# A change to a kernel

A Trainium2 kernel in raw Bass. Each change is traced through the code before it is run; then its result is given, and at the end why.

## The inputs

The reference program's inputs, by name, type and shape:

~~~text
x: float32 [8, 64, 256]
ctx_1024: float32 [8, 256, 256]
mask_BxS_ff1: float32 [8, 64]
mask_BxS2_ik0: int32 [8, 256]
L0_xattn_Ws: float32 [256, 256]
L0_xattn_W: float32 [256, 256]
L0_xattn_w: float32 [256, 1]
L0_xattn_b: float32 [1, 256]
L0_xattn_Wcw: float32 [1, 256]
L0_xattn_bcw: float32 [1]
L0_xattn_Wcb: float32 [1, 256]
L0_xattn_bcb: float32 [1]
L0_attn_W_qkv: float32 [768, 256]
L0_attn_b_qkv: float32 [768]
L0_attn_W_out: float32 [256, 256]
L0_attn_b_out: float32 [256]
L0_ffn_gate_w: float32 [256, 8]
L0_ffn_gate_b: float32 [8]
L0_ffn_w1: float32 [8, 256, 512]
L0_ffn_b1: float32 [8, 512]
L0_ffn_w2: float32 [8, 256, 512]
L0_ffn_b2: float32 [8, 512]
L0_ffn_wg: float32 [8, 512, 512]
L0_ffn_bg: float32 [8, 512]
L0_ffn_w3: float32 [8, 512, 256]
L0_ffn_b3: float32 [8, 256]
L1_xattn_ws_w: float32 [256, 4096]
L1_xattn_sa_wq: float32 [256, 256]
L1_xattn_sa_wk: float32 [256, 256]
L1_xattn_sa_wv: float32 [256, 256]
L1_xattn_qa_q: float32 [64, 256]
L1_xattn_qa_wk: float32 [256, 256]
L1_xattn_qa_wv: float32 [256, 256]
L1_xattn_mn_w: float32 [64, 256]
L1_xattn_hn_w: float32 [64, 256]
L1_attn_Wq: float32 [16, 256, 16]
L1_attn_Wk: float32 [16, 256, 16]
L1_attn_Wv: float32 [16, 256, 16]
L1_attn_gn_weight: float32 [256]
L1_attn_gn_bias: float32 [256]
L1_attn_Wout: float32 [256, 256]
L1_ffn_w_gate: float32 [256, 8]
L1_ffn_w1: float32 [8, 256, 1024]
L1_ffn_b1: float32 [8, 1024]
L1_ffn_w2: float32 [8, 1024, 256]
L1_ffn_b2: float32 [8, 256]
~~~

## The kernel

This version passes the check below. Parts that the changes do not touch are left out, as marked.

~~~python
from contextlib import ExitStack
import numpy as np
import concourse.bass as bass
from concourse import mybir
F32 = mybir.dt.float32
I32 = mybir.dt.int32
U32 = mybir.dt.uint32
ALU = mybir.AluOpType
ACT = mybir.ActivationFunctionType
AX_X = mybir.AxisListType.X
P = 128
B, S, D, T = 8, 64, 256, 256
TOK = B * S
NQ = TOK // P
KT = D // P
H, HD = 16, D // 16
HH = H // KT
STRIDE, WIN = 8, 16
NWIN = T // STRIDE
TPAD = T + STRIDE
# ... lines 21 to 24 left out
NEG = -1e30
NT_ROWS = NT_MAX + 4
LN_EPS, GN_EPS, RMS_EPS = 1e-5, 1e-5, 1.1920929e-07
HEAD = 1
SLOTS = 4
# ... lines 30 to 36 stand in the diff
E0_COLS = dict(w1=KT * F0, w2=KT * F0, wg=4 * F0, w3=4 * D, b1=4, b2=4, bg=4, b3=D)
E1_COLS = dict(w1=KT * F1, w2=8 * D, b1=8, b2=D)
def offsets(cols):
    at, out = 0, {}
    for name, n in cols.items():
        out[name] = (at, n)
        at += n
    return out, at
W_AT, W_N = offsets(W_COLS)
C_AT, C_N = offsets(C_COLS)
V_AT, V_N = offsets(V_COLS)
R_AT, R_N = offsets(R_COLS)
E0_AT, E0_N = offsets(E0_COLS)
E1_AT, E1_N = offsets(E1_COLS)
def perceiver(nc, x_in, ctx_rows, ctx_cols, mask_in, w_in, c_in, v_in, r_in, ws_in, e0_in, e1_in, out):
    with ExitStack() as ctx:
# ... lines 53 to 55 left out
        def sem(name):
            if name not in sems:
                sems[name] = ctx.enter_context(nc.semaphore(name))
            return sems[name]
        bank = [ctx.enter_context(nc.psum_tensor(f"bank{i}", [P, 512], F32)) for i in range(8)]
# ... lines 61 to 67 left out
        def C(name, *dims):
            return _view(c_sb, C_AT[name], dims)
        def V(name, *dims):
            return _view(v_sb, V_AT[name], dims)
# ... lines 72 to 75 left out
        lnT = sb("lnT", [P, KT, TOK])
# ... lines 77 to 84 left out
        arena_a = sb("arena_a", [P, 2 * E0_N + NQ * D])
        hbuf = arena_a[:, 0:4 * 2048].rearrange("p (s g k t) -> p s g k t", s=SLOTS, g=4, k=KT)
        tmp = arena_a[:, 2 * E0_N:2 * E0_N + NQ * D].rearrange("p (q d) -> p q d", q=NQ)
        arena_s = sb("arena_s", [P, 2 * E0_N])
        slot = [arena_s[:, 0:E0_N], arena_s[:, E0_N:2 * E0_N],
                arena_a[:, 0:E0_N], arena_a[:, E0_N:2 * E0_N]]
        arena_b = sb("arena_b", [P, 11264])
        at = [0]
        def carve(n):
            a = at[0]
            at[0] += n
            assert at[0] <= 11264, at[0]
            return arena_b[:, a:a + n]
        ctxT = carve(KT * B * TPAD).rearrange("p (k b t) -> p k b t", k=KT, b=B)
        ctxN = carve((B + 2) * 2 * D).rearrange("p (b h d) -> p b h d", b=B + 2, h=2)
        txs = carve(KT * 2 * T).rearrange("p (k b t) -> p k b t", k=KT, b=2)
        rho = carve(T)
# ... lines 102 to 107 stand in the diff
        oT = carve(KT * TOK).rearrange("p (k t) -> p k t", k=KT)
# ... lines 109 to 114 stand in the diff
        ws_sb = arena_c[:, 0:8 * D].rearrange("p (k d) -> p k d", k=8)
        negm = arena_c[:, 2048:2048 + (NQ + 1) * T].rearrange("p (q t) -> p q t", q=NQ + 1)
        mask_sb = negm[:, 1:, :].bitcast(I32)
        attT = arena_c[:, 3328:3328 + 4 * P].rearrange("p (h b f) -> p h b f", h=2, b=2)
# ... lines 119 to 127 left out
        hmx = sb("hmx", [P, 2, HH])
        hsum = sb("hsum", [P, 2, HH])
        hinv = sb("hinv", [P, 2, HH])
        gstat = sb("gstat", [P, KT, B])
        gvar = sb("gvar", [P, KT, B])
        grs = sb("grs", [P, KT, B])
        gsc = sb("gsc", [P, KT, B])
        ssq = sb("ssq", [P, NQ])
        mmx = sb("mmx", [P, B])
        msum = sb("msum", [P, B])
        ca = [0]
        def carve_c(*dims):
            n = int(np.prod(dims))
# ... lines 141 to 151 stand in the diff
        topf = sb("topf", [P, NQ, 2])
        oh = sb("oh", [P, NQ, 2, E])
        sel = sb("sel", [P, NQ, E])
        ntf = sb("ntf", [P, 3, E])
# ... lines 156 to 164 left out
        xrow = carve_c(D)
        xT = carve_c(KT, P)
        hT = carve_c(8, P)
        zT = carve_c(4, P)
        sT = carve_c(4, P)
        yrow = carve_c(D)
# ... lines 171 to 173 left out
        block = blk_ctx
        def bc(ap, axis, n):
            a = ap.unsqueeze(axis)
            shape = list(a.shape)
# ... lines 178 to 183 stand in the diff
                return _view(slot_of[s], (a, n), dims)
            return view
        E0 = experts(0, slot, E0_AT)
        E1 = experts(1, slot, E1_AT)
        @block.sync
        def _(sp):
            sp.dma_start(x[:], x_in.rearrange("(q p) d -> p q d", p=P)).then_inc(sem("x_in"), 16)
            sp.dma_start(w_sb[:], w_in).then_inc(sem("w_in"), 16)
            for q in range(NQ):
                for k in range(KT):
                    sp.dma_start(ctxT[:, k, 2 * q:2 * q + 2, 0:T], ctx_cols[:, k, 2 * q:2 * q + 2])\
# ... lines 195 to 199 left out
            sp.dma_start(v_sb[:], v_in).then_inc(sem("v_in"), 16)
# ... lines 201 to 204 left out
            for l in range(2):
                for rows in (xg[l], yg[l]):
                    sp.dma_start(rows.rearrange("(n p) d -> p n d", p=P),
                                 bc(zeros[:], 1, NT_ROWS)).then_inc(sem("rows_zero"), 16)
# ... lines 209 to 228 left out
        def _(pool):
            def rsqrt(k, dst, src, n):
                pool.wait_ge(sem("var_ready"), k + 1)
                pool.tensor_tensor(dst, src, mhalf[:, 0:n], ALU.pow).then_inc(sem("rstd_ready"), 1)
            passes = [0]
            def passed():
                passes[0] += 1
                pool.tensor_tensor(token[:], mhalf[:, 0:1], mhalf[:, 0:1], ALU.add).then_inc(sem("passed"), 1)
# ... lines 237 to 240 left out
            pool.memset(ctxT[:, :, :, T:TPAD], 0.0).then_inc(sem("pool_const"), 1)
# ... lines 242 to 245 left out
            with pool.Fori(0, NQ) as p:
                pool.wait_ge(sem("staged"), p * 3 + 3)
                for j in range(32):
                    pool.wait_ge(sem("slot_free"), p * 32 + (j + 1))
                    pool.tensor_tensor(hbuf[:, j % SLOTS, 3], txs[:, :, 1, :],
                                       fts[:, :, 96 + j:97 + j].broadcast_to([P, KT, T]), ALU.add)\
# ... lines 252 to 258 stand in the diff
            pool.memset(vblk[:], 0.0).then_inc(sem("vblk_zero"), 1)
            for i in range(2 * NQ):
# ... lines 261 to 266 stand in the diff
                pool.wait_ge(sem("ln_ready"), 4 * (n_in + 1))
                pool.wait_ge(sem(f"rid{l}"), 1)
                for q in range(NQ):
                    for c in range(2):
# ... lines 271 to 273 left out
            def more_weights(l, e_in, n_cols, next_in, next_cols):
                for e in range(E):
                    s = e % SLOTS
                    end = pool.value_load(meta[0:1, 2, e:e + 1], min_val=1, max_val=NT_MAX)
                    if e + SLOTS < E:
                        pool.wait_ge(sem(f"y_evac{l}"), HEAD + end)
                        passed()
                        pool.dma_start(slot[s][:, 0:n_cols], e_in[e + SLOTS]).then_inc(sem(f"slot{s}_in"), 16)
                    elif next_in is not None:
                        pool.wait_ge(sem(f"y_evac{l}"), HEAD + end)
                        passed()
                        pool.dma_start(slot[s][:, 0:next_cols], next_in[s]).then_inc(sem(f"slot{s}_in"), 16)
# ... lines 286 to 311 left out
        def _(act):
            for name in ("s_done", "h_done", "y_stored0", "y_stored1"):
                act.sem_inc(sem(name), HEAD)
            def lnT_half(k):
                act.wait_ge(sem("tr_ready"), k + 1)
                act.activation(lnT[:, 0, :], bank[0][:], ACT.Copy).then_inc(sem("lnT0_ready"), 1)
# ... lines 318 to 328 left out
            for m in range(KT):
                act.wait_ge(sem("feat_mm"), m + 1)
                act.activation(featT[:, m, :], bank[2 + m][:], ACT.Identity,
                               bias=W("bvec")[:, m:m + 1]).then_inc(sem("feat_ready"), 1)
            def exp_scores(n):
                act.wait_ge(sem("nmax_ready"), n + 1)
                act.activation(rho[:], rho[:], ACT.Exp, bias=nmax[:],
                               accum_out=rsum[:, n:n + 1] if isinstance(n, int) else rsum[:, bass.ds(n, 1)])\
                   .then_inc(sem("att_exp"), 1)
            with act.Fori(0, NQ) as p:
                for j in range(32):
                    if j == 7:
                        exp_scores(p)
                    act.wait_ge(sem("h_filled"), HEAD + p * 32 + (j + 1))
                    act.wait_ge(sem("h_filled3"), HEAD + p * 32 + (j + 1))
# ... lines 344 to 359 stand in the diff
                    _evac_prT(act, sem, prT, bank, i - 1)
# ... lines 361 to 382 stand in the diff
                               accum_out=ssq[:, q:q + 1]).then_inc(sem("mem_sq"), 1)
            def tile0(s, n):
                act.wait_ge(sem("y_mm0"), HEAD + n)
                for m in range(4):
                    act.wait_ge(sem("g_mm"), HEAD + n * 2 + (m // 2 + 1))
                    act.activation(sT[:, m, :], bank[5 + m // 2][:, (m % 2) * P:(m % 2 + 1) * P], ACT.Silu,
                                   bias=E0(s, "bg")[:, m:m + 1]).then_inc(sem("s_done"), 1)
# ... lines 390 to 393 left out
            def tile1(s, n):
                act.wait_ge(sem("y_mm1"), HEAD + n)
                for m in range(8):
                    act.wait_ge(sem("h_mm"), n * 4 + (m // 2 + 1))
                    act.activation(hT[:, m, :], bank[1 + m // 2][:, (m % 2) * P:(m % 2 + 1) * P], ACT.Gelu,
                                   bias=E1(s, "b1")[:, m:m + 1]).then_inc(sem("h_done"), 1)
                store(1, n)
            for s in range(SLOTS):
                act.wait_ge(sem(f"slot{s}_in"), 16)
# ... lines 403 to 408 left out
            for k in range(KT):
                act.wait_ge(sem("k_mm1"), k + 1)
                act.activation(kT[:, k, :], bank[4 + k][:], ACT.Copy).then_inc(sem("kT_ready1"), 1)
            for q in range(NQ):
                for c in range(2):
# ... lines 414 to 416 left out
                    v_ps = bank[6 + q // 2][:, (q % 2) * D:(q % 2 + 1) * D].rearrange("p (g c e) -> p g c e", c=2, e=HD)
                    vz_v = vz[:, q].rearrange("p (g c) (d e) -> p g c d e", c=2, e=HD)
                    act.activation(vz_v[:, :, c, c, :], v_ps[:, :, c, :], ACT.Copy).then_inc(sem("vz_ready"), 1)
            lnT_half(4)
            act.wait_ge(sem("gd_ready1"), 1)
            act.activation(ge[:], gd[:], ACT.Exp).then_inc(sem("ge_ready1"), 1)
            for s in range(SLOTS):
                act.wait_ge(sem(f"slot{s}_in"), 16 * 3)
            ffn_loop(1, tile1)
        @block.tensor
        def _(pe):
# ... lines 428 to 459 left out
            pe.matmul(bank[0][:, 0:T], zeros[:, 0:P], zeros[:], start=True, stop=True).then_inc(sem("rho_open"), 1)
# ... lines 461 to 466 left out
            def attend(n, i):
                h, b2 = i // 2, i % 2
# ... lines 469 to 475 left out
                    ins.then_inc(sem("txth_mm"), 1)
            def pair(p, last):
                for j in range(32):
# ... lines 479 to 501 left out
                    if j >= 16:
                        i, m = j // 2 - 8, j % 2
                        ins = pe.matmul(bank[2 + m][:, 0:D], ws_sb[:, i, m * P:(m + 1) * P],
                                        ctxT[:, i % 2, :, bass.ds(p * 4 + i // 2, NWIN, step=STRIDE)],
# ... lines 506 to 509 left out
                pair(p, False)
            pair(NQ - 1, True)
            for m in range(KT):
                ins = pe.matmul(bank[2 + m][:, 0:D], zeros[:, 0:P], zeros[:], start=False, stop=True)
            ins.then_inc(sem("sm_mm"), 1)
# ... lines 515 to 520 stand in the diff
            pe.wait_ge(sem("v_in"), 16)
# ... lines 522 to 563 stand in the diff
                        ins = pe.matmul(bank[6 + k][32 * g:32 * g + 32, b * S:(b + 1) * S],
# ... lines 565 to 576 stand in the diff
                    for k in range(KT):
                        ins = pe.matmul(bank[2 * l + 4 - 4 * l + q // 2][:, (q % 2) * D:(q % 2 + 1) * D],
                                        oT[:, k, q * P:(q + 1) * P], w[:, k, :], start=(k == 0), stop=(k == KT - 1))
                    ins.then_inc(sem(f"o_mm{l}"), 1)
            out_proj(0, V("wo", KT, D))
            def route(l, k, n):
# ... lines 583 to 585 left out
                g = V(f"gw{l}", KT, E)
                for q in range(NQ):
                    for kt in range(KT):
                        ins = pe.matmul(bank[7][:, q * E:(q + 1) * E], lnT[:, kt, q * P:(q + 1) * P], g[:, kt, :],
                                        start=(kt == 0), stop=(kt == KT - 1))
                ins.then_inc(sem(f"lg_mm{l}"), 1)
                pe.wait_ge(sem(f"sel{l}"), 1)
                ones, tri = C("ones"), C("tri")
                for q in range(NQ):
                    for i in range(q + 1):
                        pe.matmul(bank[7][:, 64 + q * E:64 + (q + 1) * E], ones if i < q else tri, sel[:, i, :],
                                  start=(i == 0), stop=(i == q))
                for i in range(NQ):
# ... lines 599 to 621 stand in the diff
                                   mpr[:, 4 * h:4 * h + 4, :].rearrange("p b n -> p (b n)"), ident)
            ins.then_inc(sem("mp_tr"), 1)
            pe.wait_ge(sem("ptm_ready"), 1)
            pe.wait_ge(sem("qv_ready"), 2)
            for q in range(NQ):
                pe.matmul(bank[2 + q // 2][:, (q % 2) * D:(q % 2 + 1) * D], ptm[:, q, :], qv[:, q // 2, :],
                          start=True, stop=True).then_inc(sem("mem_mm"), 1)
            pe.wait_ge(sem("mem_sq"), NQ)
            pe.matmul(bank[7][:, 192:192 + NQ], C("bmean"), ssq[:], start=True, stop=True).then_inc(sem("mss_mm"), 1)
            def rows_turn(l, n):
                pe.wait_ge(sem(f"row_in{l}"), n * 16 + 16)
                for kt in range(KT):
                    ins = pe.transpose(bank[0][:, kt * P:(kt + 1) * P], xrow[:, kt * P:(kt + 1) * P], ident)
                ins.then_inc(sem(f"row_used{l}"), 1)
            def ffn_loop(l, tile_body):
                pe.wait_ge(sem(f"meta{l}"), 1)
                rows_turn(l, 0)
                with pe.Fori(0, 2) as half:
                    for s in range(SLOTS):
# ... lines 641 to 643 left out
                        with pe.Fori(0, nt) as t:
                            n = first + t
                            pe.wait_ge(sem(f"slot{s}_in"), half * 16 + 16 * (1 + 2 * l))
# ... lines 647 to 689 left out
            pe.matmul(bank[7][:, 192:192 + NQ], C("bmean"), ssq[:], start=True, stop=True).then_inc(sem("hss_mm"), 1)
# ... lines 691 to 703 left out
            def scores1(i):
# ... lines 705 to 714 left out
                ins.then_inc(sem("sc_mm1"), 1)
# ... lines 716 to 748 left out
        def _(dve):
            chained = [0]
            def link(ins):
                chained[0] += 1
                ins.then_inc(sem("dve_chain"), 1)
                dve.wait_ge(sem("dve_chain"), chained[0])
            def layer_norm(k, n, ready=None):
# ... lines 756 to 763 left out
                dve.tensor_scalar(veps[:], mv[:, :, 1], LN_EPS, None, ALU.add).then_inc(sem("var_ready"), 1)
                dve.wait_ge(sem("rstd_ready"), k + 1)
                for q in range(NQ):
                    dve.tensor_scalar(ln[:, q, :], x[:, q, :], mv[:, q, 0:1], rstd[:, q:q + 1], ALU.subtract,
                                      ALU.mult).then_inc(sem("ln_ready"), 1)
            def lnT_half(k):
                dve.wait_ge(sem("tr_ready"), k + 1)
                dve.tensor_copy(lnT[:, 1, :], bank[1][:]).then_inc(sem("lnT1_ready"), 1)
# ... lines 772 to 780 left out
            dve.memset(hmx[:], 0.0).then_inc(sem("slot_free"), SLOTS)
# ... lines 782 to 787 left out
            def max_scores(n):
                dve.wait_ge(sem("rho_evac"), n + 1)
                dve.tensor_reduce(nmax[:], rho[:], AX_X, ALU.max, negate=True).then_inc(sem("nmax_ready"), 1)
# ... lines 791 to 796 left out
            def context_dots(n):
                dve.wait_ge(sem("txth_mm"), n + 1)
                dve.wait_ge(sem("dots_ready"), HEAD + 2 * n)
                for c, w in enumerate(("wcw", "wcb")):
                    d = dots[:, n, c:c + 1] if isinstance(n, int) else dots[:, bass.ds(n, 1), c]
                    dve.tensor_tensor_reduce(out=junk[:, c * D:(c + 1) * D], in0=bank[7][:, 0:D], in1=V(w),
                                             scale=1.0, scalar=0.0, op0=ALU.mult, op1=ALU.add,
                                             accum_out=d).then_inc(sem("dots_ready"), 1)
            with dve.Fori(0, NQ) as p:
# ... lines 806 to 812 left out
                for j in range(32):
# ... lines 814 to 816 left out
                    if j == 12:
                        dve.wait_ge(sem("mask_in"), 16)
                        row = bass.ds(p + 1, 1)
                        dve.tensor_scalar(negm[:, row, :].rearrange("p o t -> p (o t)"),
                                          negm[:, row, :].rearrange("p o t -> p (o t)").bitcast(I32), -NEG, NEG,
                                          ALU.mult, ALU.add).then_inc(sem("negm_ready"), 1)
# ... lines 823 to 826 left out
                    if j == 28:
                        dve.wait_ge(sem("v_in"), 16)
# ... lines 829 to 834 left out
            dve.wait_ge(sem("slot_free"), NQ * 32 + SLOTS)
            masked_scores(slice(NQ, NQ + 1), NQ)
# ... lines 837 to 843 left out
            dve.tensor_tensor(wbpre[:], dots[:, 1:, :], bc(rinv[:], 2, 2), ALU.mult).then_inc(sem("wbpre_ready"), 1)
            dve.wait_ge(sem("wbs_ready"), 2)
            for q in range(NQ):
                ins = dve.scalar_tensor_tensor(out=x[:, q, :], in0=ln[:, q, :], scalar=wbs[:, 0, q:q + 1],
                                               in1=x[:, q, :], op0=ALU.mult, op1=ALU.add)
            link(ins)
            for q in range(NQ):
                dve.tensor_scalar(x[:, q, :], x[:, q, :], wbs[:, 1, q:q + 1], None, ALU.add)\
                   .then_inc(sem("x1_ready"), 1)
# ... lines 853 to 882 stand in the diff
                link(dve.tensor_reduce(hmx[:, i % 2, :], sc, AX_X, ALU.max))
                if i >= 3:
                    dve.wait_ge(sem("pr_tr"), i - 2)
                dve.tensor_tensor(pr[:, i % 3, :].rearrange("p (h m) -> p h m", h=HH), sc,
                                  bc(hmx[:, i % 2, :], 2, S), ALU.subtract).then_inc(sem("sc_shift"), 1)
            def norm0(i):
                dve.wait_ge(sem("sc_exp"), i + 1)
                v = pr[:, i % 3, :].rearrange("p (h m) -> p h m", h=HH)
                link(dve.tensor_reduce(hsum[:, i % 2, :], v, AX_X, ALU.add))
                if i >= 2:
                    dve.wait_ge(sem("sc_norm"), i - 1)
# ... lines 894 to 903 stand in the diff
                    for q in range(NQ):
                        ins = dve.tensor_tensor(x[:, q, :], x[:, q, :], bias, ALU.add)
                    link(ins)
                for q in range(NQ):
                    dve.wait_ge(sem(f"o_mm{l}"), 2 * (q // 2) + 2)
                    ins = dve.tensor_tensor(x[:, q, :], bank[4 - 2 * l + q // 2][:, (q % 2) * D:(q % 2 + 1) * D],
                                            x[:, q, :], ALU.add)
                link(ins)
            add_out(0, V("bo"), 0)
            def route(l, k, n, kt_):
# ... lines 914 to 917 left out
                if l == 0:
                    link(dve.tensor_tensor(lg[:], lg_ps, bc(V("gb0"), 1, NQ), ALU.add))
                else:
                    link(dve.tensor_copy(lg[:], lg_ps))
# ... lines 922 to 927 left out
                dve.tensor_tensor(gd[:], top[:, :, 1], top[:, :, 0], ALU.subtract).then_inc(sem(f"gd_ready{l}"), 1)
# ... lines 929 to 931 left out
                dve.tensor_tensor(sel[:], oh[:, :, 0, :], oh[:, :, 1, :], ALU.add).then_inc(sem(f"sel{l}"), 1)
                dve.wait_ge(sem(f"ge_ready{l}"), 1)
                link(dve.tensor_scalar(gden[:], ge[:], 1.0, None, ALU.add))
                link(dve.reciprocal(gw[:, :, 0], gden[:]))
                link(dve.tensor_tensor(gw[:, :, 1], ge[:], gw[:, :, 0], ALU.mult))
                dve.wait_ge(sem(f"pos_mm{l}"), 1)
                cnt = bank[7][:, 128:128 + E]
                link(dve.tensor_scalar(ntf[:, 0, :], cnt, float(P), 1.0, ALU.is_gt, ALU.add))
                for t in (2, 3):
                    link(dve.scalar_tensor_tensor(out=ntf[:, 0, :], in0=cnt, scalar=float(t * P), in1=ntf[:, 0, :],
                                                  op0=ALU.is_gt, op1=ALU.add))
                link(dve.tensor_tensor_scan(ntf[:, 2, :], C("ones")[:, 0:E], ntf[:, 0, :], 0.0, ALU.mult, ALU.add))
                link(dve.tensor_tensor(ntf[:, 1, :], ntf[:, 2, :], ntf[:, 0, :], ALU.subtract))
                pos = bank[7][:, 64:64 + NQ * E].rearrange("p (q e) -> p q e", q=NQ)
                link(dve.scalar_tensor_tensor(out=rowf[:], in0=bc(ntf[:, 1, :], 1, NQ), scalar=float(P), in1=pos,
                                              op0=ALU.mult, op1=ALU.add))
                link(dve.tensor_tensor(ohr[:], oh[:], bc(rowf[:], 2, 2), ALU.mult))
                link(dve.tensor_reduce(ridf[:], ohr[:], AX_X, ALU.add))
# ... lines 950 to 959 stand in the diff
            dve.tensor_tensor(mpr[:], mpr[:], bc(mmx[:], 2, NWIN), ALU.mult).then_inc(sem("mem_norm"), 1)
            dve.wait_ge(sem("mp_tr"), 1)
            pmask = C("pmask", 2, P)
            for q in range(NQ):
                h = q // 2
                ins = dve.tensor_tensor(ptm[:, q, :], bank[5][:, h * P:(h + 1) * P], pmask[:, q % 2, :], ALU.mult)
            ins.then_inc(sem("ptm_ready"), 1)
            dve.wait_ge(sem("mss_mm"), 1)
            dve.tensor_scalar(veps[:], bank[7][:, 192:192 + NQ], RMS_EPS, None, ALU.add).then_inc(sem("var_ready"), 1)
            dve.wait_ge(sem("rstd_ready"), 4)
            for q in range(NQ):
                ins = dve.scalar_tensor_tensor(out=memn[:, q, :], in0=bank[2 + q // 2][:, (q % 2) * D:(q % 2 + 1) * D],
                                               scalar=rinv[:, q:q + 1], in1=V("mnw"), op0=ALU.mult, op1=ALU.mult)
# ... lines 973 to 977 left out
            def ffn_loop(l, tile_body, b_of):
                dve.wait_ge(sem(f"meta{l}"), 1)
                rows_copy(l, 0)
                with dve.Fori(0, 2) as half:
                    for s in range(SLOTS):
# ... lines 983 to 985 left out
                        with dve.Fori(0, nt) as t:
# ... lines 987 to 991 left out
                            dve.tensor_tensor(yrow[:], bank[7][:, 0:D], b_of(s), ALU.add).then_inc(sem(f"y_evac{l}"), 1)
            def tile0(s, n):
                dve.wait_ge(sem("g_mm"), HEAD + n * 2)
                for m in range(4):
# ... lines 996 to 999 left out
                    dve.scalar_tensor_tensor(out=zT[:, m, :], in0=bank[3 + m % 2][:, 0:P],
                                             scalar=E0(s, "b2")[:, m:m + 1], in1=hT[:, m, :], op0=ALU.add,
                                             op1=ALU.mult).then_inc(sem("z_done"), 1)
# ... lines 1003 to 1015 left out
            for q in range(NQ):
                dve.tensor_tensor(ln[:, q, :], ln[:, q, :], memn[:, q, :], ALU.add).then_inc(sem("h2_ready"), 1)
            dve.wait_ge(sem("hss_mm"), 1)
            dve.tensor_scalar(veps[:], bank[7][:, 192:192 + NQ], RMS_EPS, None, ALU.add).then_inc(sem("var_ready"), 1)
# ... lines 1020 to 1024 left out
            for q in range(NQ):
                dve.tensor_tensor(x[:, q, :], x[:, q, :], tmp[:, q, :], ALU.add).then_inc(sem("x_ready"), 1)
# ... lines 1027 to 1035 left out
            def decay(i):
                k = i // NQ
                dve.wait_ge(sem("sc_mm1"), i + 1)
# ... lines 1039 to 1042 left out
            def evac_o1(k):
                dve.wait_ge(sem("pv_tile1"), NQ * (k + 1))
                for b2 in range(2):
                    dst = oT[:, k, :].rearrange("p (q b s) -> p q b s", q=NQ, b=2)[:, :, b2, :]
# ... lines 1047 to 1057 left out
            dve.tensor_reduce(gstat[:].rearrange("p k b -> p (k b)"), o4, AX_X, ALU.add).then_inc(sem("gsum_ready"), 1)
# ... lines 1059 to 1062 left out
            dve.tensor_reduce(gstat[:].rearrange("p k b -> p (k b)"), sq, AX_X, ALU.add).then_inc(sem("gsum_ready"), 1)
# ... lines 1064 to 1085 left out
def _evac_prT(act, sem, prT, bank, i):
# ... lines 1087 to 1089 left out
    act.activation(prT[:, i % 2, :], bank[0][:], ACT.Copy).then_inc(sem("prT_ready"), 1)
# ... lines 1091 to 1101 left out
def layout(i):
    def rows(w):
        k = w.shape[0] // P
        return w.reshape(k, P, -1).transpose(1, 0, 2).reshape(P, -1)
    def col(v):
        return v.reshape(-1, P).T
    def wide(v):
        return np.broadcast_to(v.reshape(1, -1), (P, v.size))
# ... lines 1110 to 1113 left out
    l, m = np.arange(S)[None, :], np.arange(S)[:, None]
    gam = np.array([1.0 - 2.0 ** (-5 - (8 * h) // H) for h in range(H)], np.float32)
    power = np.where(l >= m, gam[:, None, None] ** np.maximum(l - m, 0).astype(np.float32), 0).astype(np.float32)
    power = power * np.float32(HD ** -0.5)
    decay = np.tile(power.transpose(1, 0, 2).reshape(S, -1), (2, 1))
    f = np.float32
    consts = dict(
        tri=(ar[:, None] < ar[None, :]).astype(f), ones=np.ones((P, P), f),
        gmean=(ar[:, None] // HD == ar[None, :] // HD).astype(f) / f(HD * S),
        bmean=(ar[:, None] // S == ar[None, :] // S).astype(f) / f(S * D),
        pmask=np.concatenate([(ar[:, None] // NWIN == 2 * c + ar[None, :] // S).astype(f) for c in range(2)], 1),
        hmask=(ar[:, None] // HD == np.arange(HH)[None, :]).astype(f), decay=decay.astype(f),
        iota=np.tile(np.arange(E, dtype=f), (P, 1)))
    w = dict(Ws=rows(i["L0_xattn_Ws"]), W=rows(i["L0_xattn_W"]), wvec=col(i["L0_xattn_w"]), bvec=col(i["L0_xattn_b"]),
# ... lines 1128 to 1136 stand in the diff
        gnw=col(i["L1_attn_gn_weight"]), gnb=col(i["L1_attn_gn_bias"]))
    r = dict(rq=heads(i["L1_attn_Wq"]), rk=heads(i["L1_attn_Wk"]), rv=heads(i["L1_attn_Wv"]),
             ro=rows(i["L1_attn_Wout"]))
    def erows(a):
        return np.stack([rows(a[e]) for e in range(E)])
    def ecol(a):
        return np.stack([col(a[e]) for e in range(E)])
    def ewide(a):
        return np.stack([wide(a[e]) for e in range(E)])
    e0 = dict(w1=erows(i["L0_ffn_w1"]), w2=erows(i["L0_ffn_w2"]), wg=erows(i["L0_ffn_wg"]), w3=erows(i["L0_ffn_w3"]),
              b1=ecol(i["L0_ffn_b1"]), b2=ecol(i["L0_ffn_b2"]), bg=ecol(i["L0_ffn_bg"]), b3=ewide(i["L0_ffn_b3"]))
    e1 = dict(w1=erows(i["L1_ffn_w1"]), w2=erows(i["L1_ffn_w2"]), b1=ecol(i["L1_ffn_b1"]), b2=ewide(i["L1_ffn_b2"]))
    c = i["ctx_1024"]
    ws = i["L1_xattn_ws_w"].T.reshape(NQ, 8, P, D).transpose(0, 2, 1, 3)
    mask = np.repeat(i["mask_BxS2_ik0"], S, axis=0).reshape(NQ, P, T).transpose(1, 0, 2)
    return dict(
        x_in=np.ascontiguousarray(i["x"].reshape(TOK, D)),
# ... lines 1154 to 1157 left out
~~~

## The check

Each version is built for the chip and then run in the instruction-level simulator with its race detector on. The run must end, and the outputs must be finite and agree with the reference within bounds. A version can fail by a data race, a semaphore race, a deadlock, NaN or inf, wrong values, a read of memory that it has not written, or a refusal by the build. The simulator fills memory that was never written with NaN and refuses most reads of bytes that still belong to an earlier tile.

## Change 1, to the kernel above

~~~diff
--- before.py
+++ after.py
@@ -30,7 +30,7 @@
 W_COLS = dict(W=KT * D, Ws=KT * D, wvec=KT, bvec=KT, ident=P)
 C_COLS = dict(tri=P, ones=P, gmean=P, bmean=P, pmask=2 * P, hmask=HH, decay=KT * HH * S,
               iota=E)
-V_COLS = dict(qkv=KT * 3 * D, wo=KT * D, bqk=4, wcw=D, wcb=D, bcw=1, bcb=1, bv=D, bo=D,
+V_COLS = dict(qkv=KT * 3 * D, wo=KT * D, bqkv=6, wcw=D, wcb=D, bcw=1, bcb=1, bo=D,
               gw0=KT * E, gb0=E, gw1=KT * E, qawk=KT * D, qawv=KT * D, qaq=KT * P, mnw=D, hnw=D,
               gnw=KT, gnb=KT)
 R_COLS = dict(rq=KT * D, rk=KT * D, rv=KT * D, ro=KT * D)
@@ -102,6 +102,7 @@
         fts = carve(KT * P).rearrange("p (k f) -> p k f", k=KT)
         at[0] = 0
         blk = carve(HH * TOK).rearrange("p (h t) -> p h t", h=HH)
+        blks = [blk, slot[3][:, 0:HH * TOK].rearrange("p (h t) -> p h t", h=HH)]
         vblk = carve(B * D).rearrange("p (b g c e) -> p b g c e", b=B, g=H // 2, c=2)
         qT = carve(KT * TOK).rearrange("p (k t) -> p k t", k=KT)
         kT = carve(KT * TOK).rearrange("p (k t) -> p k t", k=KT)
@@ -109,6 +110,11 @@
         at[0] = HH * TOK
         vz = carve(NQ * H * 32).rearrange("p (q h e) -> p q h e", q=NQ, h=H)
         assert NQ * H * 32 <= B * D
+        at[0] = HH * TOK + B * D + 3 * KT * TOK
+        smT = carve(KT * B * NWIN).rearrange("p (k n) -> p k n", k=KT)
+        qkT = carve(KT * B * NWIN).rearrange("p (k n) -> p k n", k=KT)
+        qv = carve(2 * D).rearrange("p (h d) -> p h d", h=2)
+        mpr = carve(B * NWIN).rearrange("p (b n) -> p b n", b=B)
         arena_c = sb("arena_c", [P, 5120])
         pr = arena_c[:, 0:3 * 512].rearrange("p (s n) -> p s n", s=3)
         prT = arena_c[:, 3 * 512:5 * 512].rearrange("p (s n) -> p s n", s=2)
@@ -141,11 +147,7 @@
             a = ca[0]
             ca[0] += n
             return _view(arena_c, (a, n), dims if len(dims) > 1 else ())
-        smT = carve_c(KT, B * NWIN)
-        qkT = carve_c(KT, B * NWIN)
-        mpr = carve_c(B, NWIN)
         ptm = carve_c(NQ, P)
-        qv = carve_c(2, D)
         lg = sb("lg", [P, NQ, E])
         top = sb("top", [P, NQ, 8])
         topi = sb("topi", [P, NQ, 8], U32)
@@ -178,6 +180,7 @@
             shape[axis] = n
             return a.broadcast_to(shape)
         SC = (4, 5, 1)
+        VB = (0, 2, 3, 1)
         def experts(l, slot_of, at_of):
             def view(s, name, *dims):
                 a, n = at_of[name]
@@ -252,7 +255,7 @@
                         .then_inc(sem("h_filled3"), 1)
             pool.wait_ge(sem("slot_free"), SLOTS + NQ * 32)
             pool.wait_ge(sem("staged"), 3 * NQ)
-            for s in range(SLOTS):
+            for s in range(3):
                 pool.dma_start(slot[s][:, 0:E0_N], e0_in[s]).then_inc(sem(f"slot{s}_in"), 16)
             rsqrt(1, rstd[:], veps[:], NQ)
             pool.wait_ge(sem("x1_ready"), NQ)
@@ -261,6 +264,8 @@
                 pool.wait_ge(sem("sc_inv"), i + 1)
                 v = pr[:, i % 3, :].rearrange("p (h m) -> p h m", h=HH)
                 pool.tensor_tensor(v, v, bc(hinv[:, i % 2, :], 2, S), ALU.mult).then_inc(sem("sc_norm"), 1)
+            pool.wait_ge(sem("sc_mm0"), 2 * NQ)
+            pool.dma_start(slot[3][:, 0:E0_N], e0_in[3]).then_inc(sem("slot3_in"), 16)
             def route(l, k, n_in):
                 rsqrt(k, rstd[:], veps[:], NQ)
                 pool.wait_ge(sem("rows_zero"), 64)
@@ -344,16 +349,42 @@
                     hj = hbuf[:, j % SLOTS].rearrange("p g k t -> p (g k t)")
                     act.activation(hj, hj, ACT.Tanh).then_inc(sem("h_tanh"), 1)
             exp_scores(NQ)
+            for m in range(KT):
+                act.wait_ge(sem("sm_mm"), 1)
+                act.activation(smT[:, m, :], bank[2 + m][:, 0:D], ACT.Copy).then_inc(sem("smT_ready"), 1)
             act.wait_ge(sem("v_in"), 16)
             act.wait_ge(sem("wbpre_ready"), 1)
             for c, b_ in enumerate(("bcw", "bcb")):
                 act.activation(wbs[:, c, :], wbpre[:, :, c], ACT.Tanh, bias=V(b_)).then_inc(sem("wbs_ready"), 1)
+            for m in range(KT):
+                act.wait_ge(sem("qk_mm"), m + 1)
+                act.activation(qkT[:, m, :], bank[4 + m][:, 0:D], ACT.Copy).then_inc(sem("qkT_ready"), 1)
+            for h in range(2):
+                act.wait_ge(sem("qv_mm"), 2)
+                act.activation(qv[:, h, :], bank[3][:, h * D:(h + 1) * D], ACT.Copy).then_inc(sem("qv_ready"), 1)
             lnT_half(1)
             for k in range(KT):
                 act.wait_ge(sem("k_mm0"), k + 1)
                 act.activation(kT[:, k, :], bank[4 + k][:], ACT.Identity,
-                               bias=V("bqk")[:, 2 + k:3 + k]).then_inc(sem("kT_ready0"), 1)
+                               bias=V("bqkv")[:, 2 + k:3 + k]).then_inc(sem("kT_ready0"), 1)
+            act.wait_ge(sem("mem_shift"), 1)
+            m2 = mpr[:].rearrange("p b n -> p (b n)")
+            act.activation(m2, m2, ACT.Exp, scale=1.0 / 16.0).then_inc(sem("mem_exp"), 1)
+            def values_evac(q):
+                act.wait_ge(sem("v_mm0"), q + 1)
+                if q == 0:
+                    act.wait_ge(sem("vblk_zero"), 1)
+                v_ps = bank[VB[q]][:].rearrange("p (b g c e) -> p b g c e", b=2, g=HH, c=2)
+                for c in range(2):
+                    r = slice(64 * c, 64 * c + 64)
+                    act.activation(vblk[r, 2 * q:2 * q + 2, :, c, :], v_ps[r, :, :, c, :], ACT.Copy)\
+                       .then_inc(sem("vblk_ready"), 1)
+            values_evac(0)
+            values_evac(1)
             for i in range(2 * NQ):
+                if i == 1:
+                    values_evac(2)
+                    values_evac(3)
                 act.wait_ge(sem("sc_shift"), i + 1)
                 act.activation(pr[:, i % 3, :], pr[:, i % 3, :], ACT.Exp).then_inc(sem("sc_exp"), 1)
                 if i >= 1:
@@ -361,22 +392,11 @@
             _evac_prT(act, sem, prT, bank, 2 * NQ - 1)
             for k in range(KT):
                 act.wait_ge(sem("pv_tile0"), NQ * (k + 1))
-                act.activation(oT[:, k, :], bank[6 + k][:], ACT.Copy).then_inc(sem("oT_ready0"), 1)
+                act.activation(oT[:, k, :], bank[6 + k][:], ACT.Identity, bias=V("bqkv")[:, 4 + k:5 + k])\
+                   .then_inc(sem("oT_ready0"), 1)
             lnT_half(2)
             act.wait_ge(sem("gd_ready0"), 1)
             act.activation(ge[:], gd[:], ACT.Exp).then_inc(sem("ge_ready0"), 1)
-            for m in range(KT):
-                act.wait_ge(sem("sm_mm"), 1)
-                act.activation(smT[:, m, :], bank[2 + m][:, 0:D], ACT.Copy).then_inc(sem("smT_ready"), 1)
-            for m in range(KT):
-                act.wait_ge(sem("qk_mm"), m + 1)
-                act.activation(qkT[:, m, :], bank[4 + m][:, 0:D], ACT.Copy).then_inc(sem("qkT_ready"), 1)
-            for h in range(2):
-                act.wait_ge(sem("qv_mm"), 2)
-                act.activation(qv[:, h, :], bank[6][:, h * D:(h + 1) * D], ACT.Copy).then_inc(sem("qv_ready"), 1)
-            act.wait_ge(sem("mem_shift"), 1)
-            m2 = mpr[:].rearrange("p b n -> p (b n)")
-            act.activation(m2, m2, ACT.Exp, scale=1.0 / 16.0).then_inc(sem("mem_exp"), 1)
             for q in range(NQ):
                 act.wait_ge(sem("mem_mm"), 2 * (q // 2) + 2)
                 act.activation(tmp[:, q, :], bank[2 + q // 2][:, (q % 2) * D:(q % 2 + 1) * D], ACT.Square,
@@ -515,6 +535,24 @@
             turn_att(NQ)
             for i in range(4):
                 attend(NQ, i)
+            qawk, qawv, qaq = V("qawk", KT, D), V("qawv", KT, D), V("qaq", KT, P)
+            pe.wait_ge(sem("v_in"), 16)
+            pe.wait_ge(sem("smT_ready"), 2)
+            for m in range(KT):
+                for kt in range(KT):
+                    ins = pe.matmul(bank[4 + m][:, 0:D], qawk[:, kt, m * P:(m + 1) * P], smT[:, kt, :],
+                                    start=(kt == 0), stop=(kt == KT - 1))
+                ins.then_inc(sem("qk_mm"), 1)
+            for h in range(2):
+                for kt in range(KT):
+                    ins = pe.matmul(bank[3][:, h * D:(h + 1) * D], smT[:, kt, h * P:(h + 1) * P], qawv[:, kt, :],
+                                    start=(kt == 0), stop=(kt == KT - 1))
+                ins.then_inc(sem("qv_mm"), 1)
+            pe.wait_ge(sem("qkT_ready"), 2)
+            for kt in range(KT):
+                ins = pe.matmul(bank[2][:, 0:D], qaq[:, kt, :], qkT[:, kt, :],
+                                start=(kt == 0), stop=(kt == KT - 1))
+            ins.then_inc(sem("ms_mm"), 1)
             ln_transpose(1, 1)
             for half in ("lnT0_ready", "lnT1_ready"):
                 pe.wait_ge(sem(half), 2)
@@ -522,42 +560,51 @@
             qkv = V("qkv", KT, 3 * D)
             for k in range(KT):
                 project(bank[4 + k][:], qkv, D + k * P).then_inc(sem("k_mm0"), 1)
-            for k in range(KT):
                 project(bank[6 + k][:], qkv, k * P).then_inc(sem("q_mm0"), 1)
-            for b in range(B):
-                if b >= 4:
-                    pe.wait_ge(sem("vblk_ready"), 4 * (b // 2 - 1))
-                for kt in range(KT):
-                    for c in range(2):
-                        ins = pe.matmul(bank[b % 4 // 2][64 * c:64 * c + 64, (b % 2) * D:(b % 2 + 1) * D],
-                                        lnT[:, kt, b * S:(b + 1) * S], qkv[:, kt, 2 * D:3 * D],
-                                        start=(kt == 0), stop=(kt == KT - 1))
+            def values_proj(q):
+                if q == 1:
+                    pe.wait_ge(sem("mem_shift"), 1)
+                if q == 2:
+                    pe.wait_ge(sem("qv_ready"), 2)
+                for b2 in range(2):
+                    b = 2 * q + b2
+                    for kt in range(KT):
+                        for c in range(2):
+                            ins = pe.matmul(bank[VB[q]][64 * c:64 * c + 64, b2 * D:(b2 + 1) * D],
+                                            lnT[:, kt, b * S:(b + 1) * S], qkv[:, kt, 2 * D:3 * D],
+                                            start=(kt == 0), stop=(kt == KT - 1))
                 ins.then_inc(sem("v_mm0"), 1)
             def scores0(i):
                 k, q = i // NQ, i % NQ
                 if q == 0:
-                    pe.wait_ge(sem("qT_ready0"), 2)
+                    pe.wait_ge(sem("qT_ready0"), k + 1)
                     pe.wait_ge(sem("blk_ready0"), k + 1)
+                if i == 1:
+                    pe.wait_ge(sem("kT_ready0"), 2)
+                if i == 2:
+                    pe.wait_ge(sem("vblk_ready"), 2 * NQ)
                 if i >= 3:
                     pe.wait_ge(sem("sc_shift"), i - 2)
-                if i == 2:
-                    pe.wait_ge(sem("vblk_ready"), 2 * B)
                 for b2 in range(2):
                     b = 2 * q + b2
                     ins = pe.matmul(bank[SC[i % 3]][64 * b2:64 * b2 + 64, :], qT[:, k, b * S:(b + 1) * S],
-                                    blk[:, :, b * S:(b + 1) * S], start=True, stop=True)
+                                    blks[k][:, :, b * S:(b + 1) * S], start=True, stop=True)
                 ins.then_inc(sem("sc_mm0"), 1)
-            def values0(i):
-                k, q = i // NQ, i % NQ
+            def turn0(i):
                 pe.wait_ge(sem("sc_norm"), i + 1)
-                if i >= 1:
+                if i == 0:
+                    pe.wait_ge(sem("vblk_ready"), 2)
+                else:
                     pe.wait_ge(sem("prT_ready"), i)
-                if i == 0:
-                    pe.wait_ge(sem("vblk_ready"), 2 * B)
                 for g in range(4):
                     ins = pe.transpose(bank[0][:, g * P:(g + 1) * P], pr[:, i % 3, g * P:(g + 1) * P], ident)
                 ins.then_inc(sem("pr_tr"), 1)
+            def values0(i):
+                k, q = i // NQ, i % NQ
                 pe.wait_ge(sem("prT_ready"), i + 1)
+                if i == 0:
+                    pe.wait_ge(sem("qT_ready0"), 2)
+                    pe.wait_ge(sem("vblk_ready"), 2 * NQ)
                 for b2 in range(2):
                     b = 2 * q + b2
                     for g in range(4):
@@ -565,12 +612,19 @@
                                         vblk[:, b, 4 * k + g].rearrange("p c e -> p (c e)"),
                                         prT[:, i % 2, g * P + b2 * S:g * P + (b2 + 1) * S], start=True, stop=True)
                 ins.then_inc(sem("pv_tile0"), 1)
+            values_proj(0)
             scores0(0)
+            values_proj(1)
             scores0(1)
+            values_proj(2)
+            values_proj(3)
             for i in range(2 * NQ):
                 if i + 2 < 2 * NQ:
                     scores0(i + 2)
-                values0(i)
+                turn0(i)
+                if i >= 1:
+                    values0(i - 1)
+            values0(2 * NQ - 1)
             def out_proj(l, w):
                 pe.wait_ge(sem(f"oT_ready{l}"), 2)
                 for q in range(NQ):
@@ -599,23 +653,6 @@
                     ins = pe.matmul(bank[7][:, 128:128 + E], ones, sel[:, i, :], start=(i == 0), stop=(i == NQ - 1))
                 ins.then_inc(sem(f"pos_mm{l}"), 1)
             route(0, 2, 2)
-            qawk, qawv, qaq = V("qawk", KT, D), V("qawv", KT, D), V("qaq", KT, P)
-            pe.wait_ge(sem("smT_ready"), 2)
-            for m in range(KT):
-                for kt in range(KT):
-                    ins = pe.matmul(bank[4 + m][:, 0:D], qawk[:, kt, m * P:(m + 1) * P], smT[:, kt, :],
-                                    start=(kt == 0), stop=(kt == KT - 1))
-                ins.then_inc(sem("qk_mm"), 1)
-            for h in range(2):
-                for kt in range(KT):
-                    ins = pe.matmul(bank[6][:, h * D:(h + 1) * D], smT[:, kt, h * P:(h + 1) * P], qawv[:, kt, :],
-                                    start=(kt == 0), stop=(kt == KT - 1))
-                ins.then_inc(sem("qv_mm"), 1)
-            pe.wait_ge(sem("qkT_ready"), 2)
-            for kt in range(KT):
-                ins = pe.matmul(bank[4][:, 0:D], qaq[:, kt, :], qkT[:, kt, :],
-                                start=(kt == 0), stop=(kt == KT - 1))
-            ins.then_inc(sem("ms_mm"), 1)
             pe.wait_ge(sem("mem_norm"), 1)
             for h in range(2):
                 ins = pe.transpose(bank[5][:, h * P:(h + 1) * P],
@@ -853,30 +890,26 @@
             dve.wait_ge(sem("x1_ready"), NQ)
             layer_norm(1, 1)
             lnT_half(1)
+            dve.wait_ge(sem("ms_mm"), 1)
+            ms = bank[2][:, 0:D].rearrange("p (b n) -> p b n", b=B)
+            link(dve.tensor_reduce(mmx[:], ms, AX_X, ALU.max))
+            dve.tensor_tensor(mpr[:], ms, bc(mmx[:], 2, NWIN), ALU.subtract).then_inc(sem("mem_shift"), 1)
             def masked(l, srcT):
                 def one(k):
-                    if k:
-                        dve.wait_ge(sem(f"sc_mm{l}"), NQ)
+                    dst = blks[k] if l == 0 else blk
+                    if k and l == 1:
+                        dve.wait_ge(sem("sc_mm1"), NQ)
                     for h in range(HH):
-                        ins = dve.tensor_scalar(blk[:, h, :], srcT[:, k, :], C("hmask")[:, h:h + 1], None, ALU.mult)
+                        ins = dve.tensor_scalar(dst[:, h, :], srcT[:, k, :], C("hmask")[:, h:h + 1], None, ALU.mult)
                     ins.then_inc(sem(f"blk_ready{l}"), 1)
                 return one
-            dve.wait_ge(sem("kT_ready0"), 2)
+            dve.wait_ge(sem("kT_ready0"), 1)
             mask0 = masked(0, kT)
             mask0(0)
             for k in range(KT):
                 dve.wait_ge(sem("q_mm0"), k + 1)
-                dve.tensor_scalar(qT[:, k, :], bank[6 + k][:], V("bqk")[:, k:k + 1], float(HD) ** -0.5, ALU.add,
+                dve.tensor_scalar(qT[:, k, :], bank[6 + k][:], V("bqkv")[:, k:k + 1], float(HD) ** -0.5, ALU.add,
                                   ALU.mult).then_inc(sem("qT_ready0"), 1)
-            dve.wait_ge(sem("vblk_zero"), 1)
-            bv = V("bv").rearrange("p (g c e) -> p g c e", g=HH, c=2)
-            for b in range(B):
-                dve.wait_ge(sem("v_mm0"), 2 * (b // 2) + 2)
-                v_ps = bank[b % 4 // 2][:, (b % 2) * D:(b % 2 + 1) * D].rearrange("p (g c e) -> p g c e", g=HH, c=2)
-                for c in range(2):
-                    r = slice(64 * c, 64 * c + 64)
-                    dve.tensor_tensor(vblk[r, b, :, c, :], v_ps[r, :, c, :], bv[r, :, c, :], ALU.add)\
-                       .then_inc(sem("vblk_ready"), 1)
             def shift0(i):
                 dve.wait_ge(sem("sc_mm0"), i + 1)
                 sc = bank[SC[i % 3]][:].rearrange("p (h m) -> p h m", h=HH)
@@ -894,10 +927,11 @@
                 dve.reciprocal(hinv[:, i % 2, :], hsum[:, i % 2, :]).then_inc(sem("sc_inv"), 1)
             shift0(0)
             for i in range(1, 2 * NQ):
-                if i == NQ:
-                    mask0(1)
                 shift0(i)
                 norm0(i - 1)
+                if i == 1:
+                    dve.wait_ge(sem("kT_ready0"), 2)
+                    mask0(1)
             norm0(2 * NQ - 1)
             def add_out(l, bias, n):
                 if bias is not None:
@@ -950,10 +984,6 @@
                 dve.tensor_copy(rid[:], ridf[:].rearrange("p q k -> p (q k)")).then_inc(sem(f"rid{l}"), 1)
                 dve.tensor_copy(meta[:], ntf[:]).then_inc(sem(f"meta{l}"), 1)
             route(0, 2, 2, 2)
-            dve.wait_ge(sem("ms_mm"), 1)
-            ms = bank[4][:, 0:D].rearrange("p (b n) -> p b n", b=B)
-            link(dve.tensor_reduce(mmx[:], ms, AX_X, ALU.max))
-            dve.tensor_tensor(mpr[:], ms, bc(mmx[:], 2, NWIN), ALU.subtract).then_inc(sem("mem_shift"), 1)
             dve.wait_ge(sem("mem_exp"), 1)
             link(dve.tensor_reduce(msum[:], mpr[:], AX_X, ALU.add))
             link(dve.reciprocal(mmx[:], msum[:]))
@@ -1128,9 +1158,9 @@
              ident=np.eye(P, dtype=f))
     heads = lambda a: rows(a.transpose(1, 0, 2).reshape(D, D))
     v = dict(
-        qkv=rows(i["L0_attn_W_qkv"].T), wo=rows(i["L0_attn_W_out"].T), bqk=col(i["L0_attn_b_qkv"][0:2 * D]),
+        qkv=rows(i["L0_attn_W_qkv"].T), wo=rows(i["L0_attn_W_out"].T), bqkv=col(i["L0_attn_b_qkv"]),
         wcw=wide(i["L0_xattn_Wcw"]), wcb=wide(i["L0_xattn_Wcb"]), bcw=wide(i["L0_xattn_bcw"]),
-        bcb=wide(i["L0_xattn_bcb"]), bv=wide(i["L0_attn_b_qkv"][2 * D:]), bo=wide(i["L0_attn_b_out"]),
+        bcb=wide(i["L0_xattn_bcb"]), bo=wide(i["L0_attn_b_out"]),
         gw0=rows(i["L0_ffn_gate_w"]), gb0=wide(i["L0_ffn_gate_b"]), gw1=rows(i["L1_ffn_w_gate"]),
         qawk=rows(i["L1_xattn_qa_wk"].T), qawv=rows(i["L1_xattn_qa_wv"].T), qaq=rows(np.tile(i["L1_xattn_qa_q"].T, (1, 2))),
         mnw=np.tile(i["L1_xattn_mn_w"], (2, 1)), hnw=np.tile(i["L1_xattn_hn_w"], (2, 1)),
~~~

### Trace

1. Hunks in order.
 - V columns: `bqk` and `bv` become `bqkv=6`.
 - `blks` adds a second masked buffer in `slot[3]`.
 - `smT, qkT, qv, mpr` move from `arena_c` to `arena_b`, and later `carve_c` tiles slide down.
 - `VB=(0,2,3,1)` names the value banks.
 - Pool loads three slots, then slot 3 after `sc_mm0`.
 - ACT takes the smT, qkT, qv and mem_exp work early, plus value evacuation; the bias moves to `oT`.
 - PE moves the memory matmuls before `ln_transpose(1, 1)`. Banks become 4, 5, 3, 2, and the attention loop splits into turn0 and values0.
 - DVE moves the ms reduce and both masks.
 - Host packing follows the new columns.

2. Space in `arena_b`, in fp32 columns. blk takes 8*512 = 4096, vblk 2048, and qT, kT, oT 1024 each, ending at 9216. Then smT is 9216..9728, qkT 9728..10240, qv 10240..10752 and mpr 10752..11008. The limit is 11264, so the assert holds.

3. Those columns under the earlier names. ctxT is 2*8*264 = 4224. ctxN is 10*2*256 = 5120, so 4224..9344. txs is 9344..10368, rho 10368..10624, fts 10624..10880. So smT covers the last 128 columns of ctxN (9216..9344) and part of txs. Do the last readers of each finish before the new writes?

4. txs: its readers produce hbuf entries. ACT waits for `h_filled` and `h_filled3` through the 32nd j of the last pair before its last Tanh, and the smT copy follows on ACT. The txs readers visible here are therefore finished.

5. ctxN: batch b starts at 4224+512*b, and half h adds 256. Batch 9, half 1 is 9088..9344. smT[:,0,0:128] is exactly the last 128 columns of it.

6. Who reads batch 9? `attend(n, i)` has `h, b2 = i // 2, i % 2`. Its operand line is left out, but the layout fixes much. `dots[:, 1:, :]` is used and row 0 dropped, `mask_sb = negm[:, 1:, :]`, and ctxN has B+2 batches. So turn n handles pair n-1 with two leading dummy batches. Turn NQ = 4 then needs batches 8 and 9, and i = 3 reads batch 9, half 1, over D columns. These are real context rows feeding bank 7.

7. Order of that read against the smT write. PE issues `sm_mm`, then `turn_att(NQ)`, then the four `attend(NQ, i)`. ACT does `exp_scores(NQ)`, then `act.wait_ge(sem("sm_mm"), 1)`, then writes smT[:,0,:]. `sm_mm` is raised before the attend matmuls, and the exp is an input of that turn, not its result. Could ACT evacuate attT in between? No such line stands between `exp_scores(NQ)` and the copy.

8. Could another wait close it? The old order put `act.wait_ge(sem("wbpre_ready"), 1)` ahead of smT. That follows `context_dots(NQ)`, which waits for `txth_mm`. Now the wbpre wait comes after the smT copies, and DVE's `txth_mm` wait orders nothing on ACT. By the Trainium skill's architecture page, engines have independent streams joined only through semaphores. The write is unordered against PE's read of ctxN, and the second smT half (9472..9728) misses ctxN.

9. The remaining new buffers. qkT waits for `qk_mm`, which PE issues after attend; the TensorE page gives matmuls program-order start and completion. qv over rho and fts waits for `qv_mm`, later still. mpr waits for `ms_mm`. These three close by that order.

10. Banks. qv writes bank 3 and qk banks 4/5 after `smT_ready` 2. ms writes bank 2 after `qkT_ready` 2. `values_proj(1)` reuses bank 2 after `mem_shift`, and q=2 uses bank 3 after `qv_ready` 2. Bank 1 for q=3 follows the `lnT1_ready` wait. `k_mm0` reuses 4/5 after `qkT_ready`. Earlier uses of 4/5 by the context turn are in left-out lines.

11. Attention loop. scores0(0), bank 4: `blk_ready0` 1 implies `kT_ready0` 1. scores0(1), bank 5: `kT_ready0` 2. scores0(2), bank 1: `vblk_ready` 8, which is 4 evacuations times 2. ACT reaches evacuations 2 and 3 after exp(0), which needs only scores0(0), and `values_proj(2)` and `(3)` are issued before scores0(2). No cycle here.

12. turn0(0) needs `sc_norm` 1, which Pool raises after `sc_inv` 1 from norm0(0), after shift0(1). turn0(1) needs `prT_ready` 1, which ACT gives at i=1. values0(0) follows it. For i=4, scores0 needs `blk_ready0` 2; DVE gives it at i==1 after norm0(0), with only `kT_ready0` 2 awaited. The last trip, turn0(7), values0(6), values0(7), needs `prT_ready` up to 8, and ACT evacuates index 7 after its loop. The counts meet.

13. `blks[1]` uses 4096 columns of slot 3, partly over hbuf. DVE writes it after `slot_free` NQ*32+SLOTS, and Pool's DMA waits for `sc_mm0` 8, the last reader. The value bias on `oT` is right, since normalised rows sum to one and columns 4 and 5 hold that third of the bias. Early memory work: DVE gives `wbpre_ready` before it waits for `ms_mm`, so ACT can reach qkT.

14. `arena_c` slide: ptm is now 0..512 over pr slot 0, written after `mp_tr`, past all layer-0 attention. The tiles visible after it are used from `meta0` on.

15. Weighing. The attention rework closes, while the early smT copy lands on ctxN's last 128 columns that the final context turn still needs, with no semaphore between. The attend operand is inferred from shapes, which leaves some doubt. The forecast is a data race between ACT's smT write and PE's ctxN read, first met at the end of the context phase.

Verdict before the run: it fails with a data race (chance of passing: 14 in 100).

### Result

The version failed with a data race.

~~~text
RaceCondition: Single-core race (core 0)
READ(arena_b) without proper synchronization with prior op WRITE(arena_b) which is Activation instruction #137, but this READ is only synchronized with Activation instructions through #136.
Prior Instruction I-1267 : ACT Activation wait:S[sm_mm]>=1 out=[dt.float32@arena_b_set+9216:[[11264, 128], [1, 256]]] in=[dt.float32@bank2_set:[[512, 128], [1, 256]], 0, 1, 0] func=ActivationFunctionType.Copy  update:S[smT_ready]++1
Current Instruction I-2854 :  PE Matmult out=[dt.float32@bank7_set:[[512, 128], [1, 256]]] in=[dt.float32@arena_b_set+9088:[[11264, 128], [1, 256]], dt.float32@arena_c_set+3712:[[5120, 128], [1, 128]]] start_tensor_calc=False stop_tensor_calc=True tile_size=(128, 128) tile_position=(0, 0)  update:S[txth_mm]++1
Prior Instruction Traceback:
  File 
~~~

## Trying a fix

Steps 5 to 8 found this fault. Prior I-1267 is ACT's smT copy at arena_b+9216; current I-2854 is PE's read at +9088, 256 columns, overlapping on 9216..9343. The reader raises `txth_mm`, so the copy must wait for NQ + 1 of it.

~~~diff
--- before.py
+++ after.py
@@ -350,4 +350,5 @@
                     act.activation(hj, hj, ACT.Tanh).then_inc(sem("h_tanh"), 1)
             exp_scores(NQ)
+            act.wait_ge(sem("txth_mm"), NQ + 1)
             for m in range(KT):
                 act.wait_ge(sem("sm_mm"), 1)
~~~

The last context turn raises `txth_mm` to NQ + 1, the count `context_dots(NQ)` already awaits, so no later increment is left uncounted. PE issues those matmuls before it waits for `smT_ready`, and ACT formerly waited for `wbpre_ready`, which lies behind them, at the same place, so no cycle is expected. The order also covers qkT, qv and mpr. The risk is a second fault hidden by the early stop, likely around banks 4 and 5 or the `arena_c` slide. Chance of passing: 84 in 100.

The patched version passed the check.

The run confirms that waiting for `txth_mm` at NQ + 1 removes the race without a deadlock, and that the check found no second fault behind it; the patched version was not run on a chip. The patch cures the fault. It gives up the overlap of both smT copies with the last `attend` turn, though only `m = 0` needs the order: the copy for `m = 1` misses `ctxN` and could stand before the wait, as far as the printed readers of `txs` show; that variant was not run. The forecast's `context_dots(NQ)` call stands in left-out lines.

## Why change 1 failed

The deciding rule comes from the Trainium skill's architecture page: engines order shared memory only through semaphores. Before the change, `smT` lay in `arena_c` and was copied far later, behind `wbpre_ready`, so neither the place nor the time met `ctxN`. A chip would be exposed too, since ACT may overwrite context values before PE reads them; not run.

The trace in hindsight. Steps 5 to 8 decided it; the result settles the step 6 doubt, since the message prints the inferred operand. Three side steps are inexact.
- Step 1: "both masks". Only `mask0(1)` moves. `mask0(0)` keeps its place, and the wait before it drops from `kT_ready0` 2 to 1.
- Step 11: exp(0) "needs only scores0(0)". ACT issues `values_evac(0)` and `values_evac(1)` first, so `v_mm0` 2 is needed too. PE supplies it after `scores0(0)`, so no cycle follows.
- Step 9: "qv over rho and fts". `qv` is 10240..10752, and its first 128 columns lie on `txs`.

Step 6, the `turn_att` input in step 7, the `context_dots(NQ)` call in step 8, and step 13's "over hbuf" (F0 unprinted) rested on left-out lines. The patched version passed, which agrees with the trace's finding that the attention rework closes.

To carry over. When a buffer is moved onto an arena region carved under other names, or its first write there is moved earlier, compute both column ranges and find what orders the new write after the last old read. Between two engines that is a semaphore, or a chain of them, raised once that read is complete and awaited before the write. One raised before that read, as `sm_mm` was here, does not order the read.
